# A change to a kernel

A Trainium2 kernel in raw Bass. Each change is traced through the code before it is run; then its result is given, and at the end why.

## The inputs

The reference program's inputs, by name, type and shape:

~~~text
L0_attn_a_x: float32 [4, 1024, 128]
L0_attn_a_Wq: float32 [128, 128]
L0_attn_a_Wk: float32 [128, 128]
L0_attn_a_Wv: float32 [128, 128]
L0_attn_a_Wo: float32 [128, 128]
L0_attn_b_Wq: float32 [128, 128]
L0_attn_b_bq: float32 [128]
L0_attn_b_Wk: float32 [128, 128]
L0_attn_b_bk: float32 [128]
L0_attn_b_Wv: float32 [128, 128]
L0_attn_b_bv: float32 [128]
L0_attn_b_Wa: float32 [16, 128]
L0_attn_b_ba: float32 [16]
L0_attn_b_Wb: float32 [16, 128]
L0_attn_b_bb: float32 [16]
L0_attn_b_conv_q: float32 [128, 1, 4]
L0_attn_b_conv_k: float32 [128, 1, 4]
L0_attn_b_conv_v: float32 [128, 1, 4]
L0_attn_b_Wo: float32 [128, 128]
L0_attn_b_bo: float32 [128]
L0_ffn_gate_w: float32 [128, 8]
L0_ffn_w1: float32 [8, 128, 256]
L0_ffn_w2: float32 [8, 256, 128]
L0_ffn_w3: float32 [8, 128, 256]
~~~

## The kernel

This version passes the check below. Parts that the changes do not touch are left out, as marked.

~~~python
from contextlib import ExitStack
import concourse.bass as bass
from concourse import mybir
F32 = mybir.dt.float32
BF16 = mybir.dt.bfloat16
ALU = mybir.AluOpType
ACT = mybir.ActivationFunctionType
AX = mybir.AxisListType
P = 128
H = 16
D = P // H
B = 4
S = 1024
N = B * S
NT = N // P
TB = S // P
CH = 512
# ... lines 18 to 21 left out
NPART = 3
# ... lines 23 to 26 left out
GH = 4
NQ = H // GH
E, F = 8, 256
# ... lines 30 to 32 left out
    def __init__(self, eng, sem, start=0):
        self.eng, self.sem, self.n = eng, sem, start
    def done(self, ins):
        ins.then_inc(self.sem, 1)
        self.n = self.n + 1
        self.eng.wait_ge(self.sem, self.n)
def wait_used(eng, sem, value):
    if not (isinstance(value, int) and value <= 0):
        eng.wait_ge(sem, value)
def repeat(eng, n, body):
    body(0)
    with eng.Fori(1, n) as i:
        body(i)
# ... lines 46 to 50 left out
class Mem:
    def __init__(self, nc, ctx, phase):
        self.nc, self.ctx, self.phase, self.used = nc, ctx, phase, []
    def sb(self, name, shape, dt=F32):
        return self.ctx.enter_context(self.nc.sbuf_tensor(f"{self.phase}_{name}", shape, dt))
    def ps(self, name, shape, dt=F32):
        return self.ctx.enter_context(self.nc.psum_tensor(f"{self.phase}_{name}", shape, dt))
    def sem(self, name):
        s = self.ctx.enter_context(self.nc.semaphore(f"{self.phase}_{name}"))
        self.used.append(s)
        return s
    def sems(self, name, n):
        return [self.sem(f"{name}{i}") for i in range(n)]
# ... lines 64 to 78 left out
def load_and_turn_weights(nc, g, ins):
    with ExitStack() as ctx:
# ... lines 81 to 96 left out
        s_chain = m.sem("chain")
# ... lines 98 to 120 left out
        def _(pool):
# ... lines 122 to 127 left out
            pool.affine_select(out=g.ident[:, :], in_=g.ident[:, :], compare_op=ALU.not_equal, fill=1.0,
                               base=0, pattern=[[-1, P]], channel_multiplier=1).then_inc(s_id, 1)
            for d in range(D):
                for i, w in enumerate([D / (D - 1), 1.0 / (D - 1)]):
                    v = g.varsel[:, i, 32 * i:32 * i + H]
                    pool.wait_ge(s_sel, 2 * d + i)
                    pool.affine_select(out=v, in_=v, compare_op=ALU.not_equal, fill=w, base=-H * d,
                                       pattern=[[-1, H]], channel_multiplier=1).then_inc(s_sel, 1)
# ... lines 136 to 176 left out
        s_chain = m.sem("chain")
# ... lines 178 to 202 left out
def project_qkv(nc, g, scr):
    with ExitStack() as ctx:
# ... lines 205 to 216 left out
        s_xn = m.sems("xn", 2)
# ... lines 218 to 258 left out
            def body(i, last):
                for p in range(2):
                    if not (last and p == 1):
                        normalise(i + p, 1 - p)
                    wait_used(act, s_out[p], 16 * NDMA * i)
                    for w in range(2):
                        act.wait_ge(s_proj[w][p], i + 1)
                        wait_used(act, s_var[p], i)
                        act.activation(square[w][:, p, :], ps_qk[w][p][:, :], ACT.Square).then_inc(s_sq[w][p], 1)
                        act.activation(parts[w][:, p, 0, :], ps_qk[w][p][:, :], ACT.Copy).then_inc(s_p1[w][p], 1)
                    for w in range(2):
                        act.wait_ge(s_r[w][p], i + 1)
                        act.activation(parts[w][:, p, 1, :], rest[w][:, p, :], ACT.Copy).then_inc(s_p2[w][p], 1)
                    act.wait_ge(s_var[p], i + 1)
                    act.activation(vparts[:, p, 0, :], ps_var[0:48, :], ACT.Copy).then_inc(s_v1[p], 1)
                    act.wait_ge(s_vr[p], i + 1)
                    act.activation(vparts[:, p, 1, :], vrest[:, p, :], ACT.Copy).then_inc(s_v2[p], 1)
# ... lines 276 to 285 left out
            def body(i, last):
                for p in range(2):
                    pe.wait_ge(s_xnT[p], i + 1)
                    for w in range(2):
                        wait_used(pe, s_r[w][p], i)
                        pe.matmul(ps_qk[w][p][:, :], g.wT[:, w, :], xnT[:, p, :], start=True,
                                  stop=True).then_inc(s_proj[w][p], 1)
                    wait_used(pe, s_vout[1 - p], i + p)
                    for t in range(CT):
                        mm = pe.matmul(ps_v[:, t * P:(t + 1) * P], xnT[:, p, t * P:(t + 1) * P], g.wT[:, 2, :],
                                       start=True, stop=True)
                    mm.then_inc(s_v[p], 1)
                    if not (last and p == 1):
                        turn(i + p, 1 - p)
                    wait_used(pe, s_vr[1 - p], i + p)
                    for w in range(2):
                        pe.wait_ge(s_sq[w][p], i + 1)
                        mm = pe.matmul(ps_var[0:48, :], g.varsel[:, w, :], square[w][:, p, :],
                                       start=(w == 0), stop=(w == 1))
                    mm.then_inc(s_var[p], 1)
# ... lines 306 to 339 left out
        def _(sp):
            def store(c):
                i, p = c // 2, c % 2
                tok = slice(c * CH, (c + 1) * CH)
# ... lines 344 to 364 left out
def load_terms(sp, g, scr, b, s, i):
    heads, tok, row = slice(s * GH, (s + 1) * GH), slice(b * S, (b + 1) * S), i * NPART * K1
# ... lines 367 to 376 left out
STRIP = 32
def attend(nc, g, scr):
    with ExitStack() as ctx:
# ... lines 380 to 456 left out
            def body(b, first, last):
                for s in range(NQ):
                    if not (last and s == NQ - 1):
                        max_rows(NQ * b + s + 1, (s + 1) % NQ)
                    if not last:
                        sp.wait_ge(s_prob, 2 * STEPS * (NQ * b + s + 1))
                        load(b + 1, s)
# ... lines 464 to 466 left out
        def _(pe):
            def scores_for_max(b, s, a, k):
# ... lines 469 to 475 left out
                for c in range(P // STRIP):
                    at = qt * P + c * STRIP
# ... lines 478 to 482 left out
            def scores_for_prob(b, s, j):
# ... lines 484 to 489 left out
                for c in range(P // STRIP):
                    at = kt * P + c * STRIP
# ... lines 492 to 532 left out
            def body(b, first, last):
                for s in range(NQ):
                    for i in range(STEPS):
                        a = i + LEAD
                        k, a = (1, a) if a < STEPS else (2, a - STEPS)
                        for half in range(2):
                            if not (last and s + k >= NQ):
                                scores_for_max(*nxt(b, s, k), a, half)
                            scores_for_prob(b, s, 2 * i + half)
                        w = i - PV_LAG
                        if w >= 0:
                            pv(b, s, w // 2, w % 2)
                        elif not (first and s == 0):
                            pv(*prev(b, s), (w + STEPS) // 2, w % 2)
                        if i == PV_LAG + 1 and not (first and s == 0):
                            combine(*prev(b, s), 1)
                        if i == STEPS // 2 + PV_LAG + 1:
                            combine(b, s, 0)
                        if i == STEPS - LEAD + 1 and not (last and s == NQ - 1):
                            turn_max(*nxt(b, s, 1))
# ... lines 553 to 557 left out
        def _(act):
# ... lines 559 to 568 left out
            def take_max(u):
# ... lines 570 to 572 left out
                act.activation(nm_rows[:, :], ps_acc[0][0:STEPS, 0:P], ACT.Copy).then_inc(s_split, 1)
            take_max(0)
            def body(b, first, last):
                for s in range(NQ):
                    u = NQ * b + s
                    for j in range(2 * STEPS):
                        if j == 2 * (STEPS - LEAD + 3) and not (last and s == NQ - 1):
                            take_max(u + 1)
                        if j in (COPY_AT, COPY_AT + 2) and not (first and s == 0):
                            copy_acc(*prev(b, s), 1, (j - COPY_AT) // 2)
                        if j in (STEPS + COPY_AT, STEPS + COPY_AT + 2):
                            copy_acc(b, s, 0, (j - STEPS - COPY_AT) // 2)
                        act.wait_ge(s_prob, 2 * STEPS * u + j + 1)
                        if j % GH == 0 and not (first and s == 0 and j < PROBS):
                            act.wait_ge(s_pv, 4 * TB * u + 2 * ((j - PROBS) // GH + 1))
                        act.activation(probs[:, j % PROBS, :], ps_prob[:, j % 2, :], ACT.Exp).then_inc(s_exp, 1)
# ... lines 589 to 614 left out
            def body(b, first, last):
                for s in range(NQ):
                    for i in range(STEPS):
                        a = i + LEAD
                        k, a = (1, a) if a < STEPS else (2, a - STEPS)
                        if not (last and s + k >= NQ):
                            reduce_max(*nxt(b, s, k), a)
                        if i == PV_LAG + 3 and not (first and s == 0):
                            normalise(*prev(b, s), 1)
                        if i == STEPS // 2 + PV_LAG + 3:
                            normalise(b, s, 0)
            batches(body)
            normalise(last_b, NQ - 1, 1)
def project_out_a(nc, g, ins):
    with ExitStack() as ctx:
# ... lines 630 to 655 left out
        def _(act):
            def take_o(c):
                act.wait_ge(s_turn, c + 1)
                wait_used(act, s_y, c - 1)
                act.activation(oT[:, c % 2, :], ps_t[c % 2][:, :], ACT.Copy).then_inc(s_oT, 1)
            def take_x(c):
                act.wait_ge(s_xturn, c + 1)
                wait_used(act, s_log, c - 1)
                act.activation(xT[:, c % 2, :], ps_x[c % 2][:, :], ACT.Copy).then_inc(s_xT, 1)
# ... lines 665 to 726 left out
            dve.tensor_copy(g.raw[:, :, :], ps_z[:, 0:NT * E].rearrange("p (t e) -> p t e", e=E))
# ... lines 728 to 740 stand in the diff
        wall = g.w_all[:, :, :].rearrange("p e f -> p (e f)")
        xr = m.sb("xr", [P, NT, ROW])
# ... lines 743 to 746 left out
        std = m.sb("std", [P, NT])
# ... lines 748 to 763 stand in the diff
        left = m.sb("left", [P, NT, E])
        at = m.sb("at", [P, NT, E])
# ... lines 766 to 775 left out
        base = m.sb("base", [P, PAIRS])
        slot_f = m.sb("slot_f", [P, NT])
# ... lines 778 to 791 left out
        w_f = m.sb("w_f", [1, NPASS])
# ... lines 793 to 806 stand in the diff
        wbuf = m.sb("wbuf", [P, 3, 2 * F])
        gate = m.sb("gate", [P, 3, F])
# ... lines 809 to 815 stand in the diff
        s_kept = m.sem("x_kept")
        s_eps = m.sem("eps")
        s_var = m.sem("var")
# ... lines 819 to 825 stand in the diff
        s_carry = m.sem("carry")
# ... lines 827 to 834 left out
        s_plan = m.sem("plan")
# ... lines 836 to 851 stand in the diff
        s_up = m.sem("up")
# ... lines 853 to 856 left out
        s_home = m.sems("x_back", NT // BACK)
        block = m.block()
# ... lines 859 to 865 stand in the diff
        def partners(i):
            return slice(i + 1, E) if i % 2 == 0 else slice(E - 1, i, -1)
        def pairs_of(i):
            return slice(ROW0[i], ROW0[i] + E - 1 - i)
# ... lines 870 to 881 stand in the diff
                    some = slice(i * BACK, (i + 1) * BACK)
                    sp.dma_start(g.x[:, some, :], resid_tiles[:, some, :]).then_inc(s_home[i], 16)
        @block.gpsimd
        def _(pool):
            def count_up(t, **kw):
                return pool.iota(t, base=kw.get("base", 0), pattern=kw.get("pattern", [[0, 1]]),
                                 channel_multiplier=kw.get("lanes", 0), allow_small_or_imprecise_dtypes=True)
            count_up(rank[:, :], base=E, pattern=[[-1, E]]).then_inc(s_tables, 1)
            pool.memset(unit[:, :], 1.0).then_inc(s_tables, 1)
            pool.memset(earlier[:, :], 1.0).then_inc(s_earlier, 1)
# ... lines 892 to 898 stand in the diff
            count_up(tile_from[:, :], lanes=P).then_inc(s_tables, 1)
            count_up(tile_to[:, :], base=P, lanes=P).then_inc(s_tables, 1)
            pool.memset(incid[:, :, :], 0.0).then_inc(s_incid, 1)
            pool.wait_ge(s_incid, 1)
            for i in range(E - 1):
                pool.memset(incid[:, i, pairs_of(i)], 1.0).then_inc(s_incid, 1)
                for j, e in enumerate(range(E)[partners(i)]):
# ... lines 906 to 931 stand in the diff
            pe.wait_ge(s_earlier, 2)
            pe.wait_ge(s_chosen, 1)
            pe.matmul(before, earlier[:, :], chosen[:, :], start=True, stop=True)
            pe.matmul(total, g.ones[:, :], chosen[:, :], start=True, stop=True).then_inc(s_pos, 1)
# ... lines 936 to 956 stand in the diff
                pe.wait_ge(s_gT, min(n // 2 + 1, NT))
                pe.wait_ge(s_wb, n + 1)
                wait_used(pe, s_h, n - 2)
                for i in range(2 * MF):
                    mm = pe.matmul(ps_up[n % 3][:, i * P:(i + 1) * P], wbuf[:, n % 3, i * P:(i + 1) * P],
                                   xgT[:, bass.ds(row, P)], start=True, stop=True)
                mm.then_inc(s_up, 1)
            def down(n, at0):
                pe.wait_ge(s_h, n + 1)
                wait_used(pe, s_sum, n - 1)
                for i in range(MF):
                    mm = pe.matmul(ps_y[n % 2][:, 0:P], hT[:, n % 3, i * P:(i + 1) * P],
                                   wall[:, bass.ds(at0 + (2 * F + i * P), P)], start=(i == 0), stop=(i == MF - 1))
# ... lines 970 to 986 stand in the diff
                    turn_rows(n // 2 + 2)
            for n in (NPASS - 2, NPASS - 1):
                down(n, starts.pop(n))
        @block.scalar
        def _(act):
            act.wait_ge(s_eps, 1)
            act.wait_ge(s_var, 1)
            act.activation(std[:, :], var[:, :], ACT.Sqrt, bias=eps[:, :], scale=1.0 / P).then_inc(s_std, 1)
            act.wait_ge(s_nmr, 1)
            for q in range(NPIECE):
                for tile in range(q * PIECE, (q + 1) * PIECE):
                    op = act.activation(xr[:, tile, 0:P], g.x[:, tile, :], ACT.Identity,
                                        bias=g.nmr[:, tile:tile + 1], scale=g.rstd[:, tile:tile + 1])
                op.then_inc(s_xn, 1)
# ... lines 1001 to 1009 stand in the diff
                return act.value_load(w_at[0:1, n:n + 1], min_val=0, max_val=(E - 1) * WE)
# ... lines 1011 to 1015 left out
            act.wait_ge(s_plan, 1)
# ... lines 1017 to 1025 left out
        def _(dve):
            chain = Count(dve, s_chain)
            def also(op):
                op.then_inc(s_chain, 1)
                chain.n = chain.n + 1
# ... lines 1031 to 1044 left out
            def find_best():
                wide = lambda a: a.unsqueeze(2).to_broadcast([P, NT, E])
                ranks = rank[:, :].unsqueeze(1).to_broadcast([P, NT, E])
                for i, src in enumerate((g.raw[:, :, :], left[:, :, :])):
# ... lines 1049 to 1051 left out
                    if i == 0:
                        dve.wait_ge(s_tables, 1)
# ... lines 1054 to 1065 left out
            def count_pairs():
# ... lines 1067 to 1072 left out
                dve.tensor_reduce(chosen[:, :], member[:, :, 1:NT + 1], AX.X, ALU.add).then_inc(s_chosen, 1)
            def weigh():
# ... lines 1075 to 1078 left out
                dve.tensor_tensor(xr[:, :, COL_W:COL_W + E], part[:, 0, :, :], part[:, 1, :, :],
                                  ALU.add).then_inc(s_weight, 1)
            def pair_totals():
                dve.wait_ge(s_pos, 1)
                dve.wait_ge(s_tables, 2)
# ... lines 1084 to 1086 left out
            def experts_of_tiles():
                dve.wait_ge(s_tables, 4)
# ... lines 1089 to 1092 left out
                chain.done(dve.tensor_tensor(hits[:, :, :], incid[:, :, :],
                                             meets[:, :].unsqueeze(1).to_broadcast([P, E, PAIRS]), ALU.mult))
                chain.done(dve.tensor_reduce(needed[:, :], hits[:, :, :], AX.X, ALU.max))
                dve.tensor_tensor_scan(local[:, :], unit[:, 0:E], needed[:, :], 0.0, ALU.mult,
                                       ALU.add).then_inc(s_count, 1)
            def places():
                dve.wait_ge(s_carry, 2)
                chain.done(dve.tensor_tensor_scan(place[:, :, :].rearrange("p k t -> p (k t)"),
                                                  carry[:, :, :].rearrange("p k t -> p (k t)"),
                                                  member[:, :, :].rearrange("p k t -> p (k t)"), 0.0,
# ... lines 1103 to 1108 stand in the diff
                dve.wait_ge(s_count, 1)
                chain.done(dve.scalar_tensor_tensor(out=upto[:, :], in0=local[:, :], scalar=prefix[:, 0:1],
                                                    in1=needed[:, :], op0=ALU.add, op1=ALU.mult))
# ... lines 1112 to 1134 stand in the diff
                chain.done(dve.tensor_scalar(w_f[:, :], ps_exp[:, 0:NPASS], float(E - 1 - (COL_ZERO - COL_W)), float(WE),
# ... lines 1136 to 1148 stand in the diff
            weigh()
            pair_totals()
# ... lines 1151 to 1159 stand in the diff
                dve.tensor_copy(xgT[:, j * P:(j + 1) * P], ps_g[:, j % 4 * P:(j % 4 + 1) * P]).then_inc(s_gT, 1)
            def product(n):
                dve.wait_ge(s_silu, n + 1)
                wait_used(dve, s_y, n - 2)
# ... lines 1164 to 1171 stand in the diff
                dve.scalar_tensor_tensor(out=tile, in0=ps_y[n % 2][:, 0:P], scalar=xs_flat[:, bass.ds(col, 1)],
# ... lines 1173 to 1176 left out
            for n in range(NPASS):
# ... lines 1178 to 1189 left out
def moe_layer(nc, g, ins, scr, phase, layer, norm_next, out=None):
# ... lines 1191 to 1193 left out
def project_conv(nc, g, scr, sumsq):
    with ExitStack() as ctx:
        m = Mem(nc, ctx, "conv")
        HB = S // CH
# ... lines 1198 to 1206 left out
        ps = [m.ps(f"ps{i}", [P, CH]) for i in range(3)]
        ps_g = [m.ps(f"ps_g{i}", [48, CH]) for i in range(HB)]
        ps_s = m.ps("ps_s", [P, 2, TB])
        s_pad = m.sem("padded")
        s_xn = m.sems("xn", HB)
        s_turn = m.sems("turned", HB)
# ... lines 1213 to 1219 left out
        s_y = m.sems("y", 3)
        s_z = m.sems("z", 3)
        s_sq = m.sems("squared", 2)
        s_sum = m.sem("summed")
        s_ss = m.sem("sums_out")
        s_out = m.sems("stored", 3)
# ... lines 1226 to 1232 left out
        def _(pool):
            pool.memset(u[:, :, 0:LEFT], 0.0).then_inc(s_pad, 1)
            pool.wait_ge(s_pad, 1)
            pool.memset(u[:, :, LEFT + S:], 0.0).then_inc(s_pad, 1)
        @block.tensor
        def _(pe):
            def turn(b):
                for i in range(HB):
                    pe.wait_ge(s_xn[i], b + 1)
# ... lines 1242 to 1266 left out
            def body(b, last):
                gates(b)
                if not last:
                    turn(b + 1)
                    project(b + 1)
                sums(b)
            batches(pe, body)
        @block.scalar
        def _(act):
            def normalise(b):
                for i in range(HB):
# ... lines 1278 to 1282 left out
                    ins.then_inc(s_xn[i], 1)
# ... lines 1284 to 1304 left out
            act.wait_ge(s_pad, 2)
            for w in range(3):
                first_silu(0, w)
            def body(b, last):
                if not last:
                    normalise(b + 1)
                gates(b)
                second_silu(b, 0)
                second_silu(b, 1)
                if not last:
                    first_silu(b + 1, 0)
                second_silu(b, 2)
                if not last:
                    first_silu(b + 1, 1)
                    first_silu(b + 1, 2)
            batches(act, body)
        @block.vector
        def _(dve):
# ... lines 1323 to 1339 left out
            def take_sums(b):
                dve.wait_ge(s_sum, b + 1)
                dve.tensor_copy(sumsq[:, :, bass.ds(b * TB, TB)], ps_s[:, :, :]).then_inc(s_ss, 1)
            take_turned(0)
            def body(b, last):
                convolve(b, 0)
                convolve(b, 1)
                if not last:
                    take_turned(b + 1)
                if not (isinstance(b, int) and b == 0):
                    take_sums(b - 1)
                convolve(b, 2)
# ... lines 1352 to 1360 left out
            def body(b, last):
                store_gates(b)
                for w in range(3):
                    sp.wait_ge(s_z[w], b + 1)
                    sp.dma_start(scr.qkv[w][:, bass.ds(b * S, S)], z[:, w, :]).then_inc(s_out[w], 16)
# ... lines 1366 to 1369 left out
L = 8
TH = S // 2
LB = TH // L
R = D // 2
W = P
WB = W // L
NW = S // W
def solve_and_scan(nc, g, scr, sumsq, q_scale, q, k_chan, a_chan):
    with ExitStack() as ctx:
# ... lines 1379 to 1387 left out
        kd = dec_and_windows[:, 2 * D * W:4 * D * W].rearrange("p (p2 e t) -> p p2 e t", p2=2, e=D)
# ... lines 1389 to 1392 left out
        end = m.sb("end", [P, LB])
        xv = m.sb("xv", [P, 2, R, W])
        decay = m.sb("decay", [P, 2, WB])
        St = m.sb("state", [P, R, D])
# ... lines 1397 to 1402 left out
        s_inv = m.sem("inverse_norm")
        s_turn = m.sem("norms_turned")
        s_rows = m.sem("norm_rows")
# ... lines 1406 to 1413 left out
        s_chain = m.sem("chain")
# ... lines 1415 to 1425 left out
        HALF = P // 2
# ... lines 1427 to 1431 left out
        lanes = [(th, b, slice(HALF * th + H * b, HALF * th + H * (b + 1))) for th in range(2) for b in range(B)]
        NL = len(lanes)
        @block.sync
        def _(sp):
# ... lines 1436 to 1448 left out
            def store_u(w):
# ... lines 1450 to 1452 left out
                for dh in range(2):
                    for b in range(B):
                        lane = slice(HALF * dh + H * b, HALF * dh + H * (b + 1))
                        tok = slice(b * S + w * W, b * S + (w + 1) * W)
                        sp.dma_start(scr.u[:, tok].rearrange("(h d) t -> h d t", h=H)[:, dh * R:(dh + 1) * R, :],
                                     xv[lane, p, :, :]).then_inc(s_uout[p], 16)
            def window(w):
                p, t0 = w % 2, w * W % TH
                src = slice(HALF * (w * W // TH), HALF * (w * W // TH + 1))
                tok, blocks = slice(t0, t0 + W), slice(t0 // L, t0 // L + WB)
                return p, src, tok, blocks, [slice(0, HALF), slice(HALF, P)]
            def load_w(w):
                p, src, tok, blocks, both = window(w)
                for dst in both:
                    sp.dma_start(xw[dst, p, :, :], Xw[src, tok, :]).then_inc(s_win[p], 16)
                    sp.dma_start(decay[dst, p, :], end[src, blocks]).then_inc(s_win[p], 16)
            def load_k(w):
                p, src, tok, blocks, both = window(w)
                for dst in both:
                    sp.dma_start(kd[dst, p, :, :], k[src, :, tok]).then_inc(s_win[p], 16)
            def load_v(w):
                p, src, tok, blocks, both = window(w)
                for dh, dst in enumerate(both):
                    sp.dma_start(xv[dst, p, :, :], Xv[src, dh * R:(dh + 1) * R, tok]).then_inc(s_win[p], 16)
# ... lines 1477 to 1485 left out
            for w in range(2, NW):
                store_u(w - 2)
                sp.wait_ge(s_uout[w % 2], 16 * 2 * B * (w // 2))
# ... lines 1489 to 1493 left out
            for p in range(2):
                sp.wait_ge(s_uout[p], 16 * 2 * B * (NW // 2))
# ... lines 1496 to 1498 left out
        def _(pool):
            pool.memset(dec_and_windows[:, :], 1.0).then_inc(s_one, 1)
            pool.wait_ge(s_one, 1)
            pool.memset(St[:, :, :], 0.0).then_inc(s_one, 1)
        @block.tensor
        def _(pe):
            pe.wait_ge(s_inv, 2)
            pe.transpose(ps_norm[0:NT, :], norm[:, 1, :], g.ident[:, :]).then_inc(s_turn, 1)
        @block.vector
        def _(dve):
# ... lines 1509 to 1514 left out
            dve.tensor_copy(norm_rows, ps_norm[0:NT, :]).then_inc(s_rows, 1)
# ... lines 1516 to 1581 left out
            def body(i):
                halves = [slice(r * R // 2, (r + 1) * R // 2) for r in range(2)]
                for p in range(2):
                    dve.wait_ge(s_win[p], 16 * LOADS * (i + 1))
                    for c in range(WB):
                        n = WB * (2 * i + p) + c
                        tok = slice(c * L, (c + 1) * L)
# ... lines 1589 to 1614 left out
        def _(act):
            def body(i):
                for p in range(2):
                    act.wait_ge(s_win[p], 16 * LOADS * (i + 1))
                    for c in range(WB):
                        n = WB * (2 * i + p) + c
                        if c == 0:
                            add_x(p, n, c)
                        wait_used(act, s_step[1], STEP * n)
                        if isinstance(n, int) and n == 0:
                            act.wait_ge(s_one, 2)
                        act.activation(p2[:, :, :, L], St[:, :, :], ACT.Copy, scale=decay[:, p, c:c + 1]
                                       ).then_inc(s_decayed, 1)
                        if c + 1 < WB:
                            add_x(p, n + 1, c + 1)
            act.activation(norm[:, :, :], sumsq[:, :, :], ACT.Sqrt).then_inc(s_norm, 1)
            act.wait_ge(s_rows, 1)
# ... lines 1632 to 1635 left out
            for th, b, lane in lanes:
                act.dma_start(k_scale[lane, :], scr.k_scale.rearrange("(b x t) -> x b t", b=B, x=2)[th, b]
                              .unsqueeze(0).to_broadcast([H, TH])).then_inc(s_ks, 16)
            for th, b, lane in lanes:
                act.dma_start(Xv[lane, :, :], of_half(scr.qkv[2], th, b)).then_inc(s_v, 16)
            act.wait_ge(s_chan, 32)
            act.activation(a_chan[:, :], a_chan[:, :], ACT.Sigmoid)
            def add_x(p, n, c):
                wait_used(act, s_step[1], STEP * (n - 2) + 2)
                act.activation(p1[:, c % 2, :, :, D], xv[:, p, :, c * L:(c + 1) * L], ACT.Copy
                               ).then_inc(s_addend, 1)
            repeat(act, NW // 2, body)
def delta_out(nc, g, scr, q_scale, q, k, a):
    with ExitStack() as ctx:
# ... lines 1650 to 1652 left out
        rowsel = m.sb("rowsel", [P, D])
# ... lines 1654 to 1660 stand in the diff
        xT = m.sb("xT", [P, S])
        ps_k = [m.ps(f"ps_k{p}", [P, S]) for p in range(2)]
        ps_o = m.ps("ps_o", [P, S])
        ps_y = [m.ps(f"ps_y{i}", [P, CT, P]) for i in range(2)]
        s_in = m.sems("loaded", 4)
# ... lines 1666 to 1670 left out
        s_kd = m.sem("kd")
        s_S = m.sem("S")
        s_qS = m.sem("qS")
        s_o = m.sem("o")
# ... lines 1675 to 1684 left out
        def _(sp):
            for b in range(B):
                tok = slice(b * S, (b + 1) * S)
                sp.dma_start(u[:, tok], scr.u[:, tok]).then_inc(s_in[b], 16)
        @block.gpsimd
        def _(pool):
            pool.memset(same[:, :, :], 1.0).then_inc(s_same, 1)
            pool.wait_ge(s_same, 1)
            pool.affine_select(out=same[:, :, :], in_=same[:, :, :], compare_op=ALU.is_ge, fill=0.0, base=0,
                               pattern=[[-D, H], [0, D]], channel_multiplier=1).then_inc(s_same, 1)
            pool.wait_ge(s_same, 2)
            pool.affine_select(out=same[:, :, :], in_=same[:, :, :], compare_op=ALU.is_ge, fill=0.0, base=D - 1,
# ... lines 1697 to 1702 stand in the diff
            pe.wait_ge(s_sel, 2 * D + 1)
# ... lines 1704 to 1710 stand in the diff
                mm.then_inc(s_k, 1)
            def sum_o(b, e):
                n = D * b + e
                pe.wait_ge(s_qS, n + 1)
                if e == 0:
                    wait_used(pe, s_oT, b)
                for i in range(2):
                    mm = pe.matmul(ps_o[:, i * CH:(i + 1) * CH], gather[:, e, :, :].rearrange("p h d -> p (h d)"),
                                   qS[:, e % 2, i * CH:(i + 1) * CH], start=(e == 0), stop=(e == D - 1))
                mm.then_inc(s_o, 1)
# ... lines 1721 to 1757 left out
        def _(dve):
# ... lines 1759 to 1770 left out
            for b in range(B):
                dve.wait_ge(s_in[b], 16)
# ... lines 1773 to 1779 stand in the diff
                for t in range(TB):
                    xt = g.x[:, bass.ds(b * TB + t, 1), :].rearrange("p o c -> p (o c)")
                    ins = dve.scalar_tensor_tensor(out=xt, in0=ps_y[t // CT][:, t % CT, :],
                                                   scalar=q_scale[:, bass.ds(b * TB + t, 1)], in1=xt,
                                                   op0=ALU.mult, op1=ALU.add)
                ins.then_inc(s_add, 1)
# ... lines 1786 to 1807 stand in the diff
            for b in range(B):
                act.wait_ge(s_o, D * (b + 1))
                wait_used(act, s_y, b)
                for i in range(2):
                    ins = act.activation(oT[:, i * CH:(i + 1) * CH], ps_o[:, i * CH:(i + 1) * CH], ACT.Copy)
# ... lines 1813 to 1820 left out
                act.activation(g.raw[:, b * TB:(b + 1) * TB, :], logits.rearrange("p (t e) -> p t e", e=E),
                               ACT.Copy).then_inc(s_raw, 1)
# ... lines 1823 to 1830 left out
def build(nc, ins, out, stop=None):
    g, scr = Shared(), Shared()
    scr.terms = [nc.dram_tensor(f"terms_{w}", (NPART, K1, H, N), BF16, kind="Internal").ap() for w in "qk"]
    scr.qkv = [nc.dram_tensor(f"delta_{w}", (P, N), F32, kind="Internal").ap() for w in "qkv"]
    scr.ab = nc.dram_tensor("delta_ab", (2, H, N), F32, kind="Internal").ap()
    scr.k_scale = nc.dram_tensor("delta_k_scale", (N,), F32, kind="Internal").ap()
    scr.k = nc.dram_tensor("delta_k_normed", (P, N), F32, kind="Internal").ap()
    scr.xg = nc.dram_tensor("expert_rows", (N, ROW), F32, kind="Internal").ap()
    scr.xd = nc.dram_tensor("rows_and_out", (N, P), F32, kind="Internal").ap()
    scr.u = nc.dram_tensor("delta_u", (P, N), F32, kind="Internal").ap()
    with ExitStack() as ctx:
# ... lines 1842 to 1852 left out
        g.gate_w = m.sb("gate_w", [P, E])
# ... lines 1854 to 1860 stand in the diff
        g.stats = m.sb("stats", [P, NT, 6])
# ... lines 1862 to 1914 left out
~~~

## The check

Each version is built for the chip and then run in the instruction-level simulator with its race detector on. The run must end, and the outputs must be finite and agree with the reference within bounds. A version can fail by a data race, a semaphore race, a deadlock, NaN or inf, wrong values, a read of memory that it has not written, or a refusal by the build. The simulator fills memory that was never written with NaN and refuses most reads of bytes that still belong to an earlier tile.

## Change 1, to the kernel above

~~~diff
--- before.py
+++ after.py
@@ -728,13 +728,23 @@
 PAIRS = E * (E - 1) // 2
 ROW0 = [i * (E - 1) - i * (i - 1) // 2 for i in range(E)]
 NPASS = 2 * NT + PAIRS - 1
-COL_W, COL_ZERO, ROW = P, P + 12, 144
+COL_W, COL_ID, COL_ZERO, ROW = P, P + E, P + 12, 144
 PIECE = 4
 NPIECE = NT // PIECE
-NSEM = 8
+PARTS = [0, 1, 2, 4, 8, 16, 24, 32]
 BACK = 8
 WE = 3 * F
 ONES_AT = 8
+def two_loads(nc, where, engine):
+    _, values = nc.values_load_multi_w_load_instructions(
+        where, engines=[engine], min_val=0, max_val=max(NT * ROW, E * WE),
+        skip_runtime_bounds_check_because="the plan is made of counts that the shapes bound")
+    return values
+def bounded(nc, value, low, high):
+    return nc.s_assert_within(value, low, high,
+                              skip_runtime_bounds_check_because="the plan is made of counts that the shapes bound")
+def part_of(tile):
+    return max(i for i in range(len(PARTS)) if PARTS[i] <= tile)
 def moe(nc, g, ins, scr, phase, layer, norm_next, out=None):
     with ExitStack() as ctx:
         m = Mem(nc, ctx, phase)
@@ -748,16 +758,12 @@
         eps = m.sb("eps", [P, 1])
         earlier = m.sb("earlier", [P, P])
         rank = m.sb("rank", [P, E])
-        lane = m.sb("lane", [P, 1])
         tile_from = m.sb("tile_from", [P, 1])
         tile_to = m.sb("tile_to", [P, 1])
         tile_back = m.sb("tile_back", [P, 1])
         unit = m.sb("unit", [P, NT])
         incid = m.sb("incid", [P, E, PAIRS])
         order = m.sb("order", [P, P])
-        steps = m.sb("steps", [P, NT + 1])
-        low_names = m.sb("low_names", [P, P])
-        tile_no = m.sb("tile_no", [P, NT])
         exp_f = m.sb("exp_f", [P, E])
         tile_b = m.sb("tile_b", [P, 1], BF16)
         exp_b = m.sb("exp_b", [P, E], BF16)
@@ -793,14 +799,10 @@
         c_f = m.sb("c_f", [1, NPASS])
         row_at = m.sb("row_at", [1, NPASS], mybir.dt.int32)
         w_at = m.sb("w_at", [1, NPASS], mybir.dt.int32)
-        c_at = m.sb("c_at", [1, NPASS], mybir.dt.int32)
-        above = m.sb("above", [P, NT, NT + 1])
-        full = m.sb("full", [P, NT])
-        low = m.sb("low", [P, NT])
-        high_hot = m.sb("high_hot", [P, NT, NT])
-        low_hot = m.sb("low_hot", [P, NT, P], BF16)
-        named = m.sb("named", [P, NT, 2 * NT], BF16)
-        ids = m.sb("ids", [P, NT], mybir.dt.uint32)
+        pe_at = m.sb("pe_at", [1, NPASS, 2], mybir.dt.int32)
+        dve_at = m.sb("dve_at", [1, NPASS, 2], mybir.dt.int32)
+        slot = m.sb("slot", [P, NT], mybir.dt.uint32)
+        ids = m.sb("ids", [P, NT, 2], mybir.dt.uint32)
         xs = m.sb("xs", [P, NT, ROW])
         xs_flat = xs[:, :, :].rearrange("p t o -> p (t o)")
         xgT = m.sb("xgT", [P, NT * P])
@@ -809,7 +811,6 @@
         hT = m.sb("hT", [P, 3, MF * P])
         y = m.sb("y", [P, NT * P])
         ps_p = m.ps("ps_p", [P, CH])
-        ps_i = m.ps("ps_i", [P, CH])
         ps_g = m.ps("ps_g", [P, CH])
         ps_up = [m.ps(f"ps_up{i}", [P, 2 * F]) for i in range(3)]
         ps_y = [m.ps(f"ps_y{i}", [P, CH]) for i in range(2)]
@@ -819,7 +820,6 @@
         s_std = m.sem("std")
         s_nmr = m.sem("scales")
         s_xn = m.sem("xn")
-        s_pad = m.sem("row_ends_cleared")
         s_tables = m.sem("tables")
         s_incid = m.sem("incidence")
         s_earlier = m.sem("earlier")
@@ -836,16 +836,11 @@
         s_gap = m.sem("gap")
         s_tanh = m.sem("tanh")
         s_weight = m.sem("weights_in_rows")
-        s_high = m.sem("high_hot")
-        s_lanes = m.sem("lanes_named")
-        s_named = m.sem("tiles_named")
-        s_low = m.sem("low_hot")
-        s_inv = m.sem("inverted")
-        s_ids = m.sem("ids")
-        s_rows = m.sem("rows_stored")
-        s_back = g.s_back
-        s_load = g.s_gathered
-        gathered = NT // NSEM * layer
+        s_ids = m.sem("ids_set")
+        s_slot = m.sem("slots")
+        s_scat, s_back = g.s_scat, g.s_back
+        s_load = m.sems("tiles_loaded", len(PARTS) - 1)
+        s_rid = m.sem("row_ids_loaded")
         s_gturn = m.sem("rows_turned")
         s_gT = m.sem("rowsT")
         s_wb = m.sem("weights_copied")
@@ -859,7 +854,6 @@
         before, total = ps_p[:, 0:PAIRS], ps_p[:, PAIRS:2 * PAIRS]
         ps_prefix = ps_p[:, 2 * PAIRS:2 * PAIRS + 1]
         ps_row, ps_exp = ps_p[0:1, P:2 * P], ps_p[0:1, 2 * P:3 * P]
-        ps_lane, ps_tile = ps_i[:, 0:NT], ps_i[:, NT:2 * NT]
         resid = scr.xd if out is None else out.rearrange("b s c -> (b s) c")
         resid_tiles = resid.rearrange("(t p) c -> p t c", p=P)
         landed = 16 * NT * (layer + 1)
@@ -870,12 +864,13 @@
         @block.sync
         def _(sp):
             sp.dma_start(resid_tiles, g.x[:, :, :]).then_inc(s_kept, 16)
-            sp.wait_ge(s_pad, 1)
-            sp.wait_ge(s_weight, 1)
-            for q in range(0, NPIECE, 2):
-                some = slice(q * PIECE, (q + 2) * PIECE)
-                sp.wait_ge(s_xn, q + 2)
-                sp.dma_start(scr.xg.rearrange("(t p) o -> p t o", p=P)[:, some, :], xr[:, some, :]).then_inc(s_rows, 16)
+            sp.wait_ge(s_scat, landed)
+            for i, (at, end) in enumerate(zip(PARTS, PARTS[1:])):
+                sp.dma_start(xs[:, at:end, :], scr.xg[at * P:end * P, :].rearrange("(t p) o -> p t o", p=P)
+                             ).then_inc(s_load[i], 16)
+                if i == 4:
+                    sp.dma_start(ids[:, :, :], scr.xg.bitcast(mybir.dt.uint32)[:, COL_ID:COL_ID + 2].rearrange(
+                        "(t p) o -> p t o", p=P)).then_inc(s_rid, 16)
             sp.wait_ge(s_back, landed)
             if norm_next:
                 for i in range(NT // BACK):
@@ -892,7 +887,9 @@
             pool.wait_ge(s_earlier, 1)
             pool.affine_select(out=earlier[:, :], in_=earlier[:, :], compare_op=ALU.is_gt, fill=0.0,
                                base=0, pattern=[[1, P]], channel_multiplier=-1).then_inc(s_earlier, 1)
-            pool.memset(xr[:, :, COL_W + E:ROW], 0.0).then_inc(s_pad, 1)
+            pool.iota(xr[:, :, COL_ID:COL_ID + 1].bitcast(mybir.dt.int32), pattern=[[P, NT], [0, 1]], base=0,
+                      channel_multiplier=1).then_inc(s_ids, 1)
+            pool.memset(xr[:, :, COL_ID + 1:ROW], 0.0).then_inc(s_ids, 1)
             pool.memset(carry[:, :, :], 1.0).then_inc(s_carry, 1)
             pool.wait_ge(s_carry, 1)
             pool.memset(carry[:, :, 0:1], 0.0).then_inc(s_carry, 1)
@@ -906,26 +903,23 @@
                     pool.memset(incid[:, e, ROW0[i] + j:ROW0[i] + j + 1], 1.0).then_inc(s_incid, 1)
             count_up(order[:, :], base=1, pattern=[[1, P]]).then_inc(s_tables, 1)
             count_up(exp_f[:, :], base=COL_W - COL_ZERO, pattern=[[1, E]]).then_inc(s_tables, 1)
-            count_up(steps[:, :], pattern=[[P, NT + 1]]).then_inc(s_tables, 1)
             count_up(tile_back[:, :], base=-(NT - 1) * P, lanes=P).then_inc(s_tables, 1)
-            count_up(lane[:, :], lanes=1).then_inc(s_tables, 1)
-            count_up(tile_no[:, :], pattern=[[1, NT]]).then_inc(s_tables, 1)
-            count_up(low_names[:, :], base=1 - P, pattern=[[1, P]]).then_inc(s_tables, 1)
-            pool.wait_ge(s_tables, 11)
+            pool.wait_ge(s_tables, 7)
             pool.tensor_copy(tile_b[:, :], tile_back[:, :]).then_inc(s_tables, 1)
             pool.tensor_copy(exp_b[:, :], exp_f[:, :]).then_inc(s_tables, 1)
             pool.memset(y[:, :], 0.0).then_inc(s_clear, 1)
-            pool.wait_ge(s_rows, 16 * NPIECE // 2)
-            pool.wait_ge(s_ids, 1)
+            pool.wait_ge(s_ids, 2)
+            pool.wait_ge(s_xn, NPIECE)
+            pool.wait_ge(s_weight, 1)
+            pool.wait_ge(s_slot, 1)
             for t in range(NT):
-                if t >= NSEM:
-                    pool.wait_ge(s_load[t % NSEM], 16 * (gathered + t // NSEM))
-                pool.indirect_dma_start(xs[:, t, :], None, scr.xg,
-                                        bass.IndirectOffsetOnAxis(ids[:, t:t + 1], 0)).then_inc(s_load[t % NSEM], 16)
+                pool.indirect_dma_start(scr.xg, bass.IndirectOffsetOnAxis(slot[:, t:t + 1], 0), xr[:, t, :],
+                                        None).then_inc(s_scat, 16)
             pool.wait_ge(s_kept, 16)
+            pool.wait_ge(s_rid, 16)
             for t in range(NT):
                 pool.wait_ge(s_sum, min(2 * t + PAIRS + 1, NPASS))
-                pool.indirect_dma_start(resid, bass.IndirectOffsetOnAxis(ids[:, t:t + 1], 0), y[:, t * P:(t + 1) * P],
+                pool.indirect_dma_start(resid, bass.IndirectOffsetOnAxis(ids[:, t, 0:1], 0), y[:, t * P:(t + 1) * P],
                                         None, compute_op=ALU.add).then_inc(s_back, 16)
         @block.tensor
         def _(pe):
@@ -936,21 +930,14 @@
             pe.wait_ge(s_count, 1)
             pe.matmul(ps_prefix, earlier[:, :], local[:, E - 1:E], start=True, stop=True).then_inc(s_prefix, 1)
             pe.wait_ge(s_turns, 1)
-            pe.wait_ge(s_tables, 13)
+            pe.wait_ge(s_tables, 9)
             for e in range(E):
                 pe.matmul(ps_row, tile_b[:, :], turn_of[:, e, :], start=(e == 0), stop=(e == E - 1))
             for e in range(E):
                 mm = pe.matmul(ps_exp, exp_b[:, e:e + 1], turn_of[:, e, :], start=(e == 0), stop=(e == E - 1))
             mm.then_inc(s_passes, 1)
-            pe.wait_ge(s_lanes, 1)
-            pe.wait_ge(s_named, 1)
-            for t in range(NT):
-                if t % ONES_AT == 0:
-                    pe.wait_ge(s_low, t // ONES_AT + 1)
-                mm = pe.matmul(ps_i[:, 0:2 * NT], low_hot[:, t, :], named[:, t, :], start=(t == 0), stop=(t == NT - 1))
-            mm.then_inc(s_inv, 1)
             def turn_rows(j):
-                pe.wait_ge(s_load[j % NSEM], 16 * (gathered + j // NSEM + 1))
+                pe.wait_ge(s_load[part_of(j)], 16)
                 wait_used(pe, s_gT, j)
                 pe.transpose(ps_g[:, j % 4 * P:(j % 4 + 1) * P], xs[:, j, 0:P], g.ident[:, :]).then_inc(s_gturn, 1)
             def up(n, row):
@@ -970,17 +957,17 @@
                 mm.then_inc(s_y, 1)
             pe.wait_ge(g.s_experts, 16 * 3 * E)
             pe.wait_ge(s_plan, 1)
-            def row_of(n):
-                return pe.value_load(row_at[0:1, n:n + 1], min_val=0, max_val=(NT - 1) * P)
-            def start_of(n):
-                return pe.value_load(w_at[0:1, n:n + 1], min_val=0, max_val=(E - 1) * WE)
-            row, starts = row_of(0), {0: start_of(0)}
+            def addresses(n):
+                at = two_loads(nc, pe_at[0:1, n, :], nc.tensor.engine)
+                return bounded(nc, at[0], 0, (NT - 1) * P), bounded(nc, at[1], 0, (E - 1) * WE)
+            row, start = addresses(0)
+            starts = {0: start}
             turn_rows(0)
             turn_rows(1)
             for n in range(NPASS):
                 up(n, row)
                 if n + 1 < NPASS:
-                    row, starts[n + 1] = row_of(n + 1), start_of(n + 1)
+                    row, starts[n + 1] = addresses(n + 1)
                 if n >= 2:
                     down(n - 2, starts.pop(n - 2))
                 if n % 2 == 0 and n // 2 + 2 < NT:
@@ -1001,9 +988,6 @@
                 if q == 2:
                     act.wait_ge(s_gap, 1)
                     act.activation(tanh[:, :, :], gap[:, :, :], ACT.Tanh, scale=0.5).then_inc(s_tanh, 1)
-            act.wait_ge(s_tables, 11)
-            act.wait_ge(s_high, 1)
-            act.activation(named[:, :, 0:NT], high_hot[:, :, :], ACT.Copy, scale=lane[:, 0:1]).then_inc(s_lanes, 1)
             def copy_weights(n, at0):
                 act.activation(wbuf[:, n % 3, :], wall[:, bass.ds(at0, 2 * F)], ACT.Copy).then_inc(s_wb, 1)
             def start_of(n):
@@ -1103,6 +1087,7 @@
                                                   ALU.mult, ALU.add))
                 chain.done(dve.tensor_tensor(picked[:, :, :], member[:, :, 1:NT + 1], place[:, :, 1:NT + 1], ALU.mult))
                 chain.done(dve.tensor_reduce(slot_f[:, :], picked[:, :, :].rearrange("p k t -> p t k"), AX.X, ALU.add))
+                dve.tensor_scalar(slot[:, :], slot_f[:, :], -1.0, None, ALU.add).then_inc(s_slot, 1)
             def order_passes():
                 dve.wait_ge(s_prefix, 1)
                 chain.done(dve.tensor_copy(prefix[:, :], ps_prefix))
@@ -1112,23 +1097,6 @@
                 dve.wait_ge(s_tables, 5)
                 dve.tensor_tensor(turn_of[:, :, :], order[:, :].unsqueeze(1).to_broadcast([P, E, P]),
                                   upto[:, :].unsqueeze(2).to_broadcast([P, E, P]), ALU.is_equal).then_inc(s_turns, 1)
-            def invert():
-                dve.wait_ge(s_tables, 11)
-                chain.done(dve.tensor_tensor(above[:, :, :], slot_f[:, :].unsqueeze(2).to_broadcast([P, NT, NT + 1]),
-                                             steps[:, :].unsqueeze(1).to_broadcast([P, NT, NT + 1]), ALU.is_gt))
-                dve.tensor_tensor(high_hot[:, :, :], above[:, :, 0:NT], above[:, :, 1:NT + 1],
-                                  ALU.subtract).then_inc(s_high, 1)
-                chain.done(dve.tensor_reduce(full[:, :], above[:, :, 0:NT], AX.X, ALU.add))
-                chain.done(dve.scalar_tensor_tensor(out=low[:, :], in0=full[:, :], scalar=-float(P), in1=slot_f[:, :],
-                                                    op0=ALU.mult, op1=ALU.add))
-                dve.wait_ge(s_high, 1)
-                dve.tensor_tensor(named[:, :, NT:2 * NT], high_hot[:, :, :],
-                                  tile_no[:, :].unsqueeze(2).to_broadcast([P, NT, NT]), ALU.mult).then_inc(s_named, 1)
-                for q in range(0, NT, ONES_AT):
-                    some = [P, ONES_AT, P]
-                    dve.tensor_tensor(low_hot[:, q:q + ONES_AT, :], low_names[:, :].unsqueeze(1).to_broadcast(some),
-                                      low[:, q:q + ONES_AT].unsqueeze(2).to_broadcast(some),
-                                      ALU.is_equal).then_inc(s_low, 1)
             def read_plan():
                 dve.wait_ge(s_passes, 1)
                 also(dve.tensor_scalar(row_at[:, :], ps_row[:, 0:NPASS], float((NT - 1) * P), None, ALU.add))
@@ -1136,13 +1104,12 @@
                                              ALU.min, ALU.mult))
                 also(dve.scalar_tensor_tensor(out=c_f[:, :], in0=row_at[:, :], scalar=ROW / P,
                                               in1=ps_exp[:, 0:NPASS], op0=ALU.mult, op1=ALU.add))
+                also(dve.tensor_copy(pe_at[:, :, 0], row_at[:, :]))
+                also(dve.tensor_copy(dve_at[:, :, 0], row_at[:, :]))
                 chain.done(dve.tensor_scalar(w_at[:, :], w_f[:, :], float((COL_ZERO - COL_W) * WE), None, ALU.add))
-                dve.tensor_scalar(c_at[:, :], c_f[:, :], float(COL_ZERO), None, ALU.add).then_inc(s_plan, 1)
-            def read_ids():
-                dve.wait_ge(s_inv, 1)
-                chain.done(dve.tensor_copy(full[:, :], ps_lane))
-                dve.scalar_tensor_tensor(out=ids[:, :], in0=ps_tile, scalar=float(P), in1=full[:, :],
-                                         op0=ALU.mult, op1=ALU.add).then_inc(s_ids, 1)
+                also(dve.tensor_copy(pe_at[:, :, 1], w_at[:, :]))
+                chain.done(dve.tensor_scalar(dve_at[:, :, 1], c_f[:, :], float(COL_ZERO), None, ALU.add))
+                dve.tensor_copy(w_f[:, :], w_at[:, :]).then_inc(s_plan, 1)
             spreads()
             find_best()
             count_pairs()
@@ -1151,9 +1118,7 @@
             experts_of_tiles()
             places()
             order_passes()
-            invert()
             read_plan()
-            read_ids()
             dve.wait_ge(s_plan, 1)
             def take_rows(j):
                 dve.wait_ge(s_gturn, j + 1)
@@ -1164,8 +1129,8 @@
                 dve.tensor_tensor(hT[:, n % 3, :], gate[:, n % 3, :], ps_up[n % 3][:, F:2 * F],
                                   ALU.mult).then_inc(s_h, 1)
             def add(n):
-                row = dve.value_load(row_at[0:1, n:n + 1], min_val=0, max_val=(NT - 1) * P)
-                col = dve.value_load(c_at[0:1, n:n + 1], min_val=COL_W, max_val=(NT - 1) * ROW + COL_ZERO)
+                at = two_loads(nc, dve_at[0:1, n, :], nc.vector.engine)
+                row, col = bounded(nc, at[0], 0, (NT - 1) * P), bounded(nc, at[1], COL_W, (NT - 1) * ROW + COL_ZERO)
                 dve.wait_ge(s_y, n + 1)
                 wait_used(dve, s_sum, n)
                 tile = y[:, bass.ds(row, P)]
@@ -1654,7 +1619,6 @@
         spread = m.sb("spread", [P, D, P])
         gather = m.sb("gather", [P, D, H, D])
         bo = m.sb("bo", [P, P])
-        kd = m.sb("kd", [P, 2, S])
         St = m.sb("St", [P, 2, S])
         qS = m.sb("qS", [P, 2, S])
         oT = m.sb("oT", [P, S])
@@ -1697,6 +1661,13 @@
                                pattern=[[D, H], [0, D]], channel_multiplier=-1).then_inc(s_same, 1)
             pool.wait_ge(s_same, 3)
             pool.memset(gather[:, :, :, :], 0.0).then_inc(s_same, 1)
+            for b in range(B):
+                for e in range(D):
+                    n = D * b + e
+                    pool.wait_ge(s_S, n + 1)
+                    wait_used(pool, s_o, n - 1)
+                    pool.tensor_tensor(qS[:, e % 2, :], q[:, b * S:(b + 1) * S], St[:, e % 2, :],
+                                       ALU.mult).then_inc(s_qS, 1)
         @block.tensor
         def _(pe):
             pe.matmul(ps_y[0][:, 0, :], g.ones[0:1, :], g.bo_row[:, :], start=True, stop=True).then_inc(s_bo, 1)
@@ -1704,7 +1675,7 @@
             pe.wait_ge(s_bias, 1)
             def spread_k(b, e):
                 n = D * b + e
-                wait_used(pe, s_kd, n - 1)
+                wait_used(pe, s_S, n - 1)
                 for i in range(2):
                     mm = pe.matmul(ps_k[e % 2][:, i * CH:(i + 1) * CH], spread[:, e, :],
                                    k[:, bass.ds(b * S + i * CH, CH)], start=True, stop=True)
@@ -1773,7 +1744,7 @@
             def spread_u(b, e):
                 n = D * b + e
                 dve.wait_ge(s_k, n + 1)
-                dve.tensor_tensor(kd[:, e % 2, :], u[:, bass.ds(b * S, S)], ps_k[e % 2][:, :],
+                dve.tensor_tensor(ps_k[e % 2][:, :], u[:, b * S:(b + 1) * S], ps_k[e % 2][:, :],
                                   ALU.mult).then_inc(s_kd, 1)
             def add(b):
                 dve.wait_ge(s_y, b + 1)
@@ -1786,22 +1757,17 @@
                 dve.wait_ge(s_add, b + 1)
                 for t in range(TB):
                     bn_stats_of(nc, g, b * TB + t)
-            def body(b):
-                tok = bass.ds(b * S, S)
-                spread_u(b, 0)
+            for b in range(B):
+                tok = slice(b * S, (b + 1) * S)
                 for e in range(D):
                     n = D * b + e
+                    spread_u(b, e)
                     dve.wait_ge(s_kd, n + 1)
-                    dve.tensor_tensor_scan(St[:, e % 2, :], a[:, tok], kd[:, e % 2, :], 0.0, ALU.mult,
+                    wait_used(dve, s_qS, n - 1)
+                    dve.tensor_tensor_scan(St[:, e % 2, :], a[:, tok], ps_k[e % 2][:, :], 0.0, ALU.mult,
                                            ALU.add).then_inc(s_S, 1)
-                    if e < D - 1:
-                        spread_u(b, e + 1)
-                    dve.wait_ge(s_S, n + 1)
-                    wait_used(dve, s_o, n - 1)
-                    dve.tensor_tensor(qS[:, e % 2, :], q[:, tok], St[:, e % 2, :], ALU.mult).then_inc(s_qS, 1)
-                    if e == 3 and not (isinstance(b, int) and b == 0):
+                    if e == 3 and b:
                         add(b - 1)
-            repeat(dve, B, body)
             add(B - 1)
         @block.scalar
         def _(act):
@@ -1854,7 +1820,7 @@
         g.w_all = m.sb("w_all", [P, E, 3 * F])
         g.s_experts = m.sem("experts_loaded")
         g.s_load = m.sems("terms_loaded", NQ)
-        g.s_gathered = m.sems("rows_gathered", NSEM)
+        g.s_scat = m.sem("rows_scattered")
         g.s_back = m.sem("rows_added")
         g.gate_c = m.sb("gate_c", [P, E])
         g.raw = g.wT[:, 0:2, :].rearrange("p w (t e) -> p (w t) e", e=E)
~~~

### Trace

1. Hunks in order.
- Constants: `COL_ID` = 136, `PARTS`, helpers `two_loads`, `bounded`, `part_of`; `NSEM` goes.
- MoE buffers: inversion tables go; `pe_at`, `dve_at`, `slot` and a two-wide `ids` arrive; PSUM `ps_i` goes.
- MoE semaphores: `s_pad`, `s_high` to `s_rows` go; `s_slot`, `s_scat`, `s_load` (7), `s_rid` arrive, and `s_ids` now counts Pool writes.
- SP: stores of `xr` become loads of `xs` and `ids` from `scr.xg`.
- Pool: iota into `xr`, fewer tables, scatter in place of gather.
- PE: inversion matmuls go, waits renumbered, paired address loads.
- ACT: `named` goes. DVE: `slot`, packed plan, no `invert`/`read_ids`, paired loads in `add`.
- `delta_out`: `kd` goes, the product is written in place in `ps_k`, the q·St product moves to Pool, the DVE loop is unrolled.
- `build`: `s_scat` replaces `s_gathered`.

2. Columns of `xr`. ACT writes 0:128, DVE `weigh` writes 128:136, the iota writes 136, and `memset(xr[:, :, COL_ID + 1:ROW], 0.0)` writes 137:144. The union is 144 with no overlap, so scattered rows hold no unwritten bytes. The iota gives 128t + p as int32, the row number under `"(t p) o"`. Seen as fp32 these bits are tiny subnormals, not NaN, and no printed arithmetic names column 136.

3. Is `xr` finished before the scatter? Pool waits `s_ids` 2, `s_xn` 8 (NPIECE = 32/4), `s_weight` 1 and `s_slot` 1. Each piece increments on its last activation, and ACT is a strict FIFO. All four sources are covered, the Pool-own writes included, which matters because the Trainium skill says consecutive Pool instructions do not order the Q7 cores.

4. Is `slot` the right index? The old code took `slot_f` > 128k and a low part matched against 1-128..0, so `slot_f` runs 1..4096 and the position is `slot_f` - 1. The new `-1.0, ALU.add` gives 0..4095 in uint32. `chain.done` on `slot_f` precedes it. Each slot is used once, as the old inversion needed, so the 32 scatters share no destination row; the skill's duplicate-index warning does not bite.

5. Scatter to loads. All 32 scatters add 16 to `s_scat`, and `sp.wait_ge(s_scat, landed)` asks 512 in layer 0 and 1024 in layer 1: the full total, so no partial count can satisfy it. Loads cover tiles 0:1, 1:2, 2:4, 4:8, 8:16, 16:24, 24:32, one semaphore each. `part_of(0)` = 0, `part_of(9)` = 4, `part_of(31)` = 6; each `turn_rows(j)` waits 16 on the right one. DVE reads weights in `xs_flat` behind `s_gturn`, thus behind that load.

6. `ids` comes from columns 136:138, last dim two contiguous words, 4096 runs over 16 engines, far under 65,535. Pool waits `s_rid` 16 before using `ids[:, t, 0:1]`. Does this form a cycle? SP waits only for scatters; Pool scatters wait on nothing from the loads; SP issues `ids` before waiting `s_back`. No cycle. For the second layer's overwrite of `scr.xg`, the first layer's readers are consumed through `s_load` by PE and `s_rid` by Pool; both precede that layer's output adds reaching `landed`, which SP waits for. How the phases join is in lines left out.

7. `s_tables` counts: rank 1, unit 2, tile_from 3, tile_to 4, order 5, exp_f 6, tile_back 7, then two copies to 9. Pool waits 7, PE 9; printed DVE waits are 1, 2, 4, 5. Order lands at 5, as `order_passes` wants. The removed ACT wait of 11 goes with its block, as do the DVE wait and `s_pad`.

8. Plan. `also(row_at)`, then `chain.done(w_f)` waits for both. `c_f`, `pe_at[..0]`, `dve_at[..0]` follow; `chain.done(w_at)` waits for them; `pe_at[..1]` reads `w_at` after that; `chain.done(dve_at[..1])` drains the rest. The last copy `w_f` <- `w_at` carries `s_plan`, issued only after every plan write was counted. Its overwrite of `w_f` follows the finished read. PE, ACT and DVE each wait `s_plan`.

9. Bounds: the pair limit is max(4608, 6144) = 6144. Narrowing: row 0..3968, start 0..5376, column 128..4604 in a 4608-wide view. The pair (row, start) fills `pe_at`, (row, column) fills `dve_at`, matching `at[0]`, `at[1]`. `starts` keeps n-2, n-1, n and n+1, as before. The body of `nc.values_load_multi_w_load_instructions`, behind the helper, is not printed.

10. Space: SBUF sheds `low_hot` (8 KiB), `above`, `high_hot`, `named` (about 4 KiB each) and adds little; PSUM loses a bank. `delta_out` sheds `kd` and keeps 4 + 2 + 2 banks.

11. In-place `ps_k`. `tensor_tensor` takes one SBUF and one PSUM input and writes fp32 PSUM, within the skill's rule of at most one PSUM tensor input and 4-byte writes. The scan reads `a` from SBUF and `ps_k` from PSUM, also one. DVE waits `s_kd` n+1 between, needed since DVE's drain alone does not make the read safe.
PE reuse: for n = 2 the wait is `s_S` 1, scan 0 finished; n = 9 waits 8, scan 7, same parity; n = 31 waits 30, scan 29. D = 8 is even, so e%2 equals n%2 across batches. PE's other target is the other bank pair, so no bank conflict. `start=True` overwrites the DVE-written data.

12. St and qS. Scan n waits `s_qS` n-1, meaning Pool read n-2 ended. Pool n waits `s_S` n+1 and `s_o` n-1, so matmul n-2 has read its qS slot. First trips: n = 0 and 1 skip the reuse waits; n = 2 needs 1; n = 31 needs 30. All Pool operands are SBUF, so the no-PSUM rule for GpSimd holds. Who wrote `q`? DVE formerly read it; Pool reads it behind `s_S`, after DVE's preceding work. `u` is behind the `s_in[b]` waits.

13. Could `add(b - 1)` at e = 3 block? DVE has then issued scans through 8b+3, so PE may reach `spread_k` 8b+5, and Pool can make qS through 8b+3 without DVE. Formerly `spread_k` 8b+6 was reachable. A PE order putting the output product of b-1 behind `spread_k(b, 6)` would stall; that order is in left-out lines, and two `ps_k` buffers suggest a shorter lead. The suspicion stays small.

14. Weighing. No printed line shows an unordered access, a bad count or an illegal operand. Residual risks are the unseen PE order and the paired-load helper. The riskiest new access is PE overwriting `ps_k` while DVE still uses it in place, closed by `wait_used(pe, s_S, n - 1)`. The forecast is that the version passes.

Verdict before the run: it passes the check (chance of passing: 83 in 100).

### Result

The version passed the check. It also gave the right result on a Trainium2 chip.

## Why change 1 passed

A near version failed with a semaphore race:

~~~text
SemaphoreRace: SP (I-17846) increments semaphore 220:moe1_moe_tile_loaded0 from 16 to 32 and is not ordered after PE (I-18198)'s wait for it >= 16, which can be met by SP (I-17838) (incremented it to 16) and also by this update: on hardware the wait may pass after either.
~~~

From that version to this one:

~~~diff
--- before.py
+++ after.py
@@ -732,5 +732,5 @@
 PIECE = 4
 NPIECE = NT // PIECE
-NSEM = 8
+PARTS = [0, 1, 2, 4, 8, 16, 24, 32]
 BACK = 8
 WE = 3 * F
@@ -744,4 +744,6 @@
     return nc.s_assert_within(value, low, high,
                               skip_runtime_bounds_check_because="the plan is made of counts that the shapes bound")
+def part_of(tile):
+    return max(i for i in range(len(PARTS)) if PARTS[i] <= tile)
 def moe(nc, g, ins, scr, phase, layer, norm_next, out=None):
     with ExitStack() as ctx:
@@ -838,5 +840,5 @@
         s_slot = m.sem("slots")
         s_scat, s_back = g.s_scat, g.s_back
-        s_load = m.sems("tile_loaded", NSEM)
+        s_load = m.sems("tiles_loaded", len(PARTS) - 1)
         s_rid = m.sem("row_ids_loaded")
         s_gturn = m.sem("rows_turned")
@@ -864,7 +866,8 @@
             sp.dma_start(resid_tiles, g.x[:, :, :]).then_inc(s_kept, 16)
             sp.wait_ge(s_scat, landed)
-            for t in range(NT):
-                sp.dma_start(xs[:, t, :], scr.xg[t * P:(t + 1) * P, :]).then_inc(s_load[t % NSEM], 16)
-                if t == NSEM:
+            for i, (at, end) in enumerate(zip(PARTS, PARTS[1:])):
+                sp.dma_start(xs[:, at:end, :], scr.xg[at * P:end * P, :].rearrange("(t p) o -> p t o", p=P)
+                             ).then_inc(s_load[i], 16)
+                if i == 4:
                     sp.dma_start(ids[:, :, :], scr.xg.bitcast(mybir.dt.uint32)[:, COL_ID:COL_ID + 2].rearrange(
                         "(t p) o -> p t o", p=P)).then_inc(s_rid, 16)
@@ -935,5 +938,5 @@
             mm.then_inc(s_passes, 1)
             def turn_rows(j):
-                pe.wait_ge(s_load[j % NSEM], 16 * (j // NSEM + 1))
+                pe.wait_ge(s_load[part_of(j)], 16)
                 wait_used(pe, s_gT, j)
                 pe.transpose(ps_g[:, j % 4 * P:(j % 4 + 1) * P], xs[:, j, 0:P], g.ident[:, :]).then_inc(s_gturn, 1)
~~~

The easiest place to break was the SP loads of `xs`: nothing makes SP pause between them, so several are in flight at once. The line that keeps them right is `s_load = m.sems("tiles_loaded", len(PARTS) - 1)`: seven semaphores for seven loads, each raised once, to 16. `pe.wait_ge(s_load[part_of(j)], 16)` can then be met only by the load holding tile j.

The near version issued 32 loads with `.then_inc(s_load[t % NSEM], 16)`, so `s_load[0]` served tiles 0, 8, 16 and 24. The message names `moe1_moe_tile_loaded0`. I-17838 raises it to 16 and I-17846 from 16 to 32. They are eight instructions apart, likely tiles 0 and 8. PE's I-18198 waits for 16, likely for tile 0: `16 * (j // NSEM + 1)` gives 16.

The deciding rule is in the message, and the Trainium skill's DMA page agrees: two DMAs in flight on one semaphore can fill a count together, because engines post their +1s independently. The near version on a chip: not run; there the likely harm is stale rows in `turn_rows`.

`s_scat` is also shared, by 32 scatters per layer, but SP waits for `landed`, the full 512 or 1024, so no partial count passes.

The trace in hindsight. The forecast was right. Step 5 decided it: one semaphore per load, and `landed` as a full total; the seven ranges and the `part_of` values 0, 4 and 6 recount correctly. Step 14 ranked the in-place `ps_k` as riskiest; the near run's race was in step 5's lines.

Steps 9 and 13 left doubts that rested on unprinted code: the body behind `two_loads`, and the PE order around `add(b - 1)`. Step 12's source of `q` and step 6's join between phases rested there too. The passing run and the right chip result settle that the pair loads work and that no stall occurs in this build; the simulator's detector found no race in the other two.

To carry over. When several DMAs are issued without waits between them, give each its own completion semaphore, or wait only for the total of all that are in flight; check which transfers can jointly meet each intermediate count.
